# A change to a kernel

A Trainium2 kernel in raw Bass. Each change is traced through the code before it is run; then its result is given, and at the end why.

## The inputs

The reference program's inputs, by name, type and shape:

~~~text
x: float32 [1250, 512]
src: int32 [20000]
dst: int32 [20000]
edge_attr_4: float32 [20000, 4]
edge_attr_8: float32 [20000, 8]
L0_gnn_Wq: float32 [512, 512]
L0_gnn_Wk: float32 [512, 512]
L0_gnn_Wv: float32 [512, 512]
L0_gnn_Wo: float32 [512, 512]
L0_gnn_ln1_g: float32 [512]
L0_gnn_ln1_b: float32 [512]
L0_gnn_ln2_g: float32 [512]
L0_gnn_ln2_b: float32 [512]
L0_gnn_W1: float32 [512, 256]
L0_gnn_b1: float32 [256]
L0_gnn_W2: float32 [256, 512]
L0_gnn_b2: float32 [512]
L0_ffn_gate_w: float32 [8, 512]
L0_ffn_gate_b: float32 [8]
L0_ffn_w1: float32 [8, 512, 2048]
L0_ffn_b1: float32 [8, 2048]
L0_ffn_w2: float32 [8, 2048, 512]
L0_ffn_b2: float32 [8, 512]
L1_gnn_W_up0: float32 [128, 128]
L1_gnn_W_up1: float32 [128, 128]
L1_gnn_W_mlp1: float32 [8, 64]
L1_gnn_W_mlp2: float32 [64, 64]
L1_gnn_W_mlp3: float32 [64, 64]
L1_gnn_W_mlp4: float32 [64, 512]
L1_gnn_W_out0: float32 [256, 128]
L1_gnn_W_out1: float32 [256, 128]
L1_ffn_Wr_sp: float32 [512, 8]
L1_ffn_br_sp: float32 [8]
L1_ffn_Wr_fq: float32 [512, 8]
L1_ffn_br_fq: float32 [8]
L1_ffn_Ws1: float32 [512, 256]
L1_ffn_bs1: float32 [256]
L1_ffn_Ws2: float32 [256, 512]
L1_ffn_bs2: float32 [512]
L1_ffn_W1_sp: float32 [8, 512, 256]
L1_ffn_b1_sp: float32 [8, 256]
L1_ffn_W2_sp: float32 [8, 256, 512]
L1_ffn_b2_sp: float32 [8, 512]
L1_ffn_W1_fq: float32 [8, 512, 256]
L1_ffn_b1_fq: float32 [8, 256]
L1_ffn_W2_fq: float32 [8, 256, 512]
L1_ffn_b2_fq: float32 [8, 512]
~~~

## The kernel

This version passes the check below. Parts that the changes do not touch are left out, as marked.

~~~python
import math
from contextlib import ExitStack
import concourse.bass as bass
from concourse import mybir
F32 = mybir.dt.float32
F16 = mybir.dt.float16
F32R = mybir.dt.float32r
I32 = mybir.dt.int32
U32 = mybir.dt.uint32
ALU = mybir.AluOpType
ACT = mybir.ActivationFunctionType
X_AXIS = mybir.AxisListType.X
NODES, DIM, EDGES = 1250, 512, 20000
P = 125
# ... lines 15 to 21 stand in the diff
ECOLS = EMAIN + 1
FILLS = 4
BATCH = 16
GROUP = LANES * EPP
GROUPS = (EDGES + BLOCKS * (GROUP - 1)) // GROUP
GROUPS += GROUPS % 2
ETILES = GROUPS * EPP
SLOTS = ETILES * LANES
QUADS = -(-GROUPS // 4)
# ... lines 31 to 45 left out
TT1 = (NODES + EXPERTS * (LANES - 1)) // LANES
TT1 += TT1 % 2
ROWS1 = TT1 * LANES
# ... lines 49 to 51 left out
class Chain:
    def __init__(self, engine, done):
        self.engine, self.done, self.n = engine, done, 0
    def __call__(self, instruction):
        instruction.then_inc(self.done, 1)
        self.n += 1
        self.engine.wait_ge(self.done, self.n)
def gnn_moe_gnn_moe(nc, I, out):
# ... lines 60 to 91 left out
    with top:
        sb = tile_in(top)
        X = sb("X", [P, TILES, DIM])
        FT = sb("FT", [128, KC, NODES])
        ident = sb("ident", [128, 128])
        ones = sb("ones", [128, 128])
        before = sb("before", [128, 128])
        earlier = sb("earlier", [128, 128])
# ... lines 100 to 109 stand in the diff
                w_in = sems_in(st)("wq_in", "wk_in", "wv_in")
                consts, blanked, fill_ready, filled = sems_in(st)("consts_ready", "tails_blank", "fill_ready", "rec_filled")
                routed, rows_ready, totals, recs_ready, pos_ready = sems_in(st)(
                    "routed", "rows_ready", "totals_ready", "recs_ready", "positions_ready")
                scattered = sems_in(st)("recs_scattered0", "recs_scattered1")
                stats_done, root_done, applied, turned, turned_moved = sems_in(st)(
                    "ln_stats", "ln_root", "ln_applied", "x_turned", "turned_moved")
# ... lines 117 to 119 left out
                srcI, dstI = sb("srcI", [LANES, ECOLS], I32), sb("dstI", [LANES, ECOLS], I32)
                a4, a8 = sb("a4", [LANES, ECOLS, 4]), sb("a8", [LANES, ECOLS, 8])
                pos, recs = sb("pos", [LANES, ECOLS], I32), sb("recs", [LANES, ECOLS, REC])
                dstF, dst16, posF = sb("dstF", [LANES, ECOLS]), sb("dst16", [LANES, ECOLS], F16), sb("posF", [LANES, ECOLS])
                slotI, tileI = sb("slotI", [LANES, ECOLS], I32), sb("tileI", [LANES, ECOLS], I32)
                ge, oh, cum, again = (sb("ge", [LANES, BLOCKS + 1, ECOLS], F16), sb("oh", [LANES, BLOCKS, ECOLS], F16),
                                      sb("cum", [LANES, BLOCKS, ECOLS], F16), sb("again", [LANES, BLOCKS, ECOLS], F16))
# ... lines 127 to 132 stand in the diff
                EDGE_PARTS = [(0, 24), (24, 72), (72, ECOLS)]
                stats, mv = sb("stats", [P, TILES, 6]), sb("mv", [P, TILES, 2])
                root, rstd = sb("root", [P, TILES]), sb("rstd", [P, TILES])
                HT, QT = FT, sb("QT", [128, 2, NODES])
                W = [sb(f"Wqkv{i}", [128, KC, DIM]) for i in range(3)]
                ps = pb("ps", [128, 8, 512])
                TOTALS = (6, 7)
# ... lines 140 to 142 left out
                def main_part(ap):
                    return ap[0:EMAIN * LANES].rearrange("(p c) -> p c", p=LANES)
                def main_rows(ap):
                    return ap[0:EMAIN * LANES, :].rearrange("(p c) f -> p c f", p=LANES)
                with nc.Block() as block:
                    @block.sync
                    def _(sp):
                        sp.dma_start(dstI[:, 0:EMAIN], main_part(I["dst"])).then_inc(dst_in, 16)
                        sp.wait_ge(blanked, 1)
                        sp.dma_start(dstI[0:ETAIL, EMAIN:], I["dst"][EMAIN * LANES:].rearrange("(p c) -> p c", c=1)).then_inc(dst_in, 16)
                        sp.dma_start(srcI[:, 0:EMAIN], main_part(I["src"])).then_inc(src_in, 16)
                        sp.dma_start(srcI[0:ETAIL, EMAIN:], I["src"][EMAIN * LANES:].rearrange("(p c) -> p c", c=1)).then_inc(src_in, 16)
                        sp.wait_ge(fill_ready, 1)
                        whole = rec_dram.rearrange("(p c) w -> p c w", p=LANES)
# ... lines 157 to 159 left out
                        for tile, name in ((a4, "edge_attr_4"), (a8, "edge_attr_8")):
                            sp.dma_start(tile[:, 0:EMAIN, :], main_rows(I[name])).then_inc(attr_in, 16)
                            sp.dma_start(tile[0:ETAIL, EMAIN, :], I[name][EMAIN * LANES:, :]).then_inc(attr_in, 16)
# ... lines 163 to 174 left out
                    def _(pool):
                        nc.gpsimd.memset(srcI[:, EMAIN:], 0)
                        nc.gpsimd.memset(dstI[:, EMAIN:], -1)
                        nc.gpsimd.memset(a4[:, EMAIN, :], 0.0)
                        nc.gpsimd.memset(a8[:, EMAIN, :], 0.0).then_inc(blanked, 1)
                        nc.gpsimd.memset(ident[:], 0.0)
                        nc.gpsimd.memset(before[:], 0.0)
# ... lines 182 to 187 stand in the diff
                        pool.wait_ge(consts, 1)
                        nc.gpsimd.affine_select(out=before[:], in_=before[:], compare_op=ALU.is_ge, fill=1.0,
                                                base=0, pattern=[[-1, 128]], channel_multiplier=1)
                        nc.gpsimd.affine_select(out=ident[:], in_=ident[:], compare_op=ALU.not_equal, fill=1.0,
                                                base=0, pattern=[[-1, 128]], channel_multiplier=1)
                        nc.gpsimd.affine_select(out=earlier[:], in_=earlier[:], compare_op=ALU.is_ge, fill=1.0,
                                                base=0, pattern=[[1, 128]], channel_multiplier=-1).then_inc(consts, 1)
                        pool.wait_ge(filled, 16 * FILLS)
                        pool.wait_ge(recs_ready, 5)
                        for c in range(ECOLS):
# ... lines 198 to 200 left out
                            rows_of = LANES if c < EMAIN else ETAIL
                            batch = c // BATCH
                            if c % BATCH == 0 and batch >= 2:
                                pool.wait_ge(scattered[batch % 2], 16 * BATCH * (batch // 2))
# ... lines 205 to 207 left out
                        for b in range(2):
                            mine = sum(1 for c in range(ECOLS) if c // BATCH % 2 == b)
                            pool.wait_ge(scattered[b], 16 * mine)
                    @block.vector
                    def _(dve):
# ... lines 213 to 215 left out
                        nc.vector.memset(ge[:, BLOCKS, :], 0.0)
# ... lines 217 to 223 left out
                        for b in range(BLOCKS):
                            last = nc.vector.tensor_scalar(ge[:, b, :], dst16[:], float(P * (b // 2) + HALFB * (b % 2)), None, ALU.is_ge)
                        step(last)
                        step(nc.vector.tensor_tensor(oh[:], ge[:, 0:BLOCKS, :], ge[:, 1:BLOCKS + 1, :], ALU.subtract))
# ... lines 228 to 233 left out
                        step(nc.vector.tensor_scalar(gI[:], ps[:, TOTALS[1], 0:BLOCKS], float(GROUP - 1), None, ALU.add))
# ... lines 235 to 237 left out
                        step(nc.vector.tensor_tensor_scan(start[:], ones[:, 0:BLOCKS], grp[:], 0.0, ALU.mult, ALU.add))
                        step(nc.vector.tensor_tensor(start[:], start[:], grp[:], ALU.subtract))
                        step(nc.vector.scalar_tensor_tensor(out=base[:], in0=start[:], scalar=float(GROUP),
                                                            in1=ps[:, TOTALS[0], 0:BLOCKS], op0=ALU.mult, op1=ALU.add))
                        for c0, c1 in EDGE_PARTS:
                            mine, wide = slice(c0, c1), [LANES, BLOCKS, c1 - c0]
                            step(nc.vector.tensor_tensor(tmp[:, :, mine], cum[:, :, mine], base[:].unsqueeze(2).to_broadcast(wide), ALU.add))
# ... lines 245 to 247 left out
                            step(nc.vector.tensor_scalar(tileI[:, mine], slotI[:, mine], int(math.log2(LANES)), None, ALU.arith_shift_right))
                            step(nc.vector.tensor_scalar(slotI[:, mine], slotI[:, mine], LANES - 1, None, ALU.bitwise_and))
# ... lines 250 to 253 left out
                        for t in range(TILES):
                            last = nc.vector.bn_stats(stats[:, t, :], X[:, t, :])
                        step(last)
                        for t in range(TILES):
                            last = nc.vector.bn_aggr(mv[:, t, :], stats[:, t, :])
                        last.then_inc(stats_done, 1)
                        dve.wait_ge(root_done, 1)
                        step(nc.vector.reciprocal(rstd[:], root[:]))
# ... lines 262 to 268 stand in the diff
                                step(nc.vector.scalar_tensor_tensor(out=sums[:], in0=every, scalar=start[:, b:b + 1], in1=sums[:],
                                                                    op0=ALU.is_ge, op1=ALU.add))
                        nc.vector.memset(blockI[:, 0:1], 0)
                        step(nc.vector.tensor_tensor(blockI[:, 1:], odd[:], even[:], ALU.add))
                        step(nc.vector.tensor_scalar(turnI[:, 1:], blockI[:, 1:], 1.0, None, ALU.add))
                        step(nc.vector.memset(region4[:], 0))
                        step(nc.vector.tensor_scalar(region4[:, 0:GROUPS], blockI[:, 1:], REGIONS - 1, None, ALU.bitwise_and))
                        in_quad = region4[:].rearrange("p (q k) -> p q k", k=4)
                        step(nc.vector.tensor_copy(quadI[:], in_quad[:, :, 3]))
                        for k in (2, 1, 0):
                            step(nc.vector.scalar_tensor_tensor(out=quadI[:], in0=quadI[:], scalar=float(REGIONS), in1=in_quad[:, :, k],
                                                                op0=ALU.mult, op1=ALU.add))
                        step(nc.vector.tensor_scalar(even[:], even[:], float(P - HALFB), None, ALU.mult))
                        step(nc.vector.scalar_tensor_tensor(out=low[:], in0=odd[:], scalar=float(HALFB), in1=even[:],
                                                            op0=ALU.mult, op1=ALU.add))
                        step(nc.vector.tensor_tensor(grp[:], start[:], grp[:], ALU.add))
                        step(nc.vector.tensor_scalar(endI[:], grp[:], float(EPP), float(CRING), ALU.mult, ALU.add))
                        for m in range(KC * len(CHUNKS)):
# ... lines 287 to 289 left out
                            for half in range(2):
                                mine, others = slice(DK * half, DK * (half + 1)), slice(DK * (1 - half), DK * (2 - half))
                                last = nc.vector.tensor_tensor(KT[others, 2 * j + half, c0:c0 + cn], ps[mine, n % 8, 0:cn],
                                                               KT[mine, 2 * j + half, c0:c0 + cn].bitcast(F32), ALU.subtract)
                            last.then_inc(moved, 1)
                    @block.tensor
                    def _(pe):
                        pe.wait_ge(consts, 2)
                        pe.wait_ge(rows_ready, 1)
                        nc.tensor.matmul(ps[:, TOTALS[0], 0:BLOCKS], before[:], rows[:], start=True, stop=True)
                        nc.tensor.matmul(ps[:, TOTALS[1], 0:BLOCKS], ones[:], rows[:], start=True, stop=True).then_inc(totals, 1)
# ... lines 301 to 325 left out
                    def _(act):
# ... lines 327 to 336 left out
                        for n, (which, j, c0, cn) in enumerate(jobs):
# ... lines 338 to 343 left out
                            elif which == 1:
                                for half in range(2):
                                    mine = slice(DK * half, DK * (half + 1))
                                    nc.scalar.activation(KT[mine, 2 * j + half, c0:c0 + cn], ps[mine, n % 8, 0:cn], ACT.Copy
                                                         ).then_inc(upper_moved, 1)
                            else:
                                nc.scalar.activation(V[:, j, :], ps[:P, n % 8, :], ACT.Copy).then_inc(v_moved, 1)
# ... lines 351 to 424 left out
        def query_tiles(stack):
# ... lines 426 to 430 left out
            def stage(sp, i):
                if not isinstance(i, int) or i > 0:
# ... lines 433 to 436 left out
            def split(pool, i, par):
                pool.wait_ge(q_loaded, 32 * (i + 1))
                if not isinstance(i, int):
                    pool.wait_ge(tiles_scored, i - 1)
                    pool.sem_inc(tick, 1)
                nc.gpsimd.tensor_copy(QS[par][:, 0, :, 0:P], QF[:]).then_inc(upper_ready, 1)
                pool.wait_ge(upper_ready, 2 * i + 1)
                nc.gpsimd.tensor_tensor(QS[par][:, 1, :, 0:P], QF[:], QS[par][:, 0, :, 0:P].bitcast(F32),
                                        ALU.subtract).then_inc(upper_ready, 1)
# ... lines 446 to 452 stand in the diff
            with ExitStack() as st:
                sb, pb = tile_in(st), bank_in(st)
                RECS = sb("recs_in", [128, ETILES, REC])
                loaded, numbered, cleared, steps, hot, counted, logged, evicted, zeroed, tick = sems_in(st)(
                    "recs_loaded", "nodes_numbered", "cleared", "steps", "one_hots_ready", "counted", "logged",
                    "evicted", "zeroed", "tick")
                (granted,) = sems_in(st)("region_granted")
                nodes16 = sb("nodes16", [128, HALFN], F16)
                srcI, parityI = sb("srcI", [128, ETILES], I32), sb("parityI", [128, ETILES], I32)
                halfS, local, key16 = sb("halfS", [128, ETILES]), sb("local", [128, ETILES]), sb("key16", [128, GROUPS, EPP], F16)
# ... lines 463 to 465 left out
                def groups(engine, body):
                    with engine.Fori(0, GROUPS // AHEAD) as r:
                        for k in range(AHEAD):
                            body(AHEAD * r + k, k)
                    for g in range(GROUPS // AHEAD * AHEAD, GROUPS):
                        body(g, g % AHEAD)
                with nc.Block() as block:
                    @block.sync
                    def _(sp):
                        sp.dma_start(RECS[:], rec_dram.rearrange("(p c) w -> p c w", p=128)).then_inc(loaded, 16)
                        stage(sp, 0)
# ... lines 477 to 481 left out
                    def _(pool):
                        nc.gpsimd.memset(least[:], 2.0 ** -60)
                        nc.gpsimd.iota(nodes16[:], pattern=[[1, HALFN]], base=0, channel_multiplier=0,
                                       allow_small_or_imprecise_dtypes=True).then_inc(numbered, 1)
                        def grant(g, k):
                            turn = pool.value_load(turnI[0:1, bass.ds(g + 1, 1)], min_val=1, max_val=BLOCKS)
# ... lines 488 to 490 left out
                        split(pool, 0, 0)
                    @block.vector
                    def _(dve):
# ... lines 494 to 496 left out
                        nc.vector.tensor_tensor(local[:].rearrange("p (g t) -> p g t", t=EPP),
                                                RECS[:, :, 1].rearrange("p (g t) -> p g t", t=EPP),
                                                low[:].unsqueeze(2).to_broadcast([128, GROUPS, EPP]), ALU.subtract)
# ... lines 500 to 506 left out
                        def one_hots(g, k):
                            n = EPP * g
                            dve.wait_ge(granted, g + 1)
                            dve.sem_inc(tick, 1)
                            dve.wait_ge(counted, n + EPP)
                            nc.vector.tensor_tensor(ohD[:, EPP * k:EPP * (k + 1), :],
                                                    nodes16[:, 0:2 * HALFB].unsqueeze(1).to_broadcast([128, EPP, 2 * HALFB]),
                                                    key16[:, bass.ds(g, 1), :].rearrange("p a t -> p (a t)")
                                                    .unsqueeze(2).to_broadcast([128, EPP, 2 * HALFB]), ALU.is_equal)
                            for t in range(EPP):
                                last = nc.vector.tensor_scalar(ohS[:, EPP * k + t, :], nodes16[:], halfS[:, bass.ds(n + t, 1)],
                                                               None, ALU.is_equal)
                            last.then_inc(hot, 1)
                        groups(dve, one_hots)
                    @block.tensor
                    def _(pe):
                        pe.wait_ge(cleared, 1)
                        pe.sem_inc(counted, CRING)
                        def sums(g, k, regions):
                            region = ((regions >> (2 * k)) & (REGIONS - 1)) * REGION
                            pe.wait_ge(hot, g + 1)
                            pe.sem_inc(tick, 1)
                            for t in range(EPP):
                                slot = EPP * k + t
                                for c0, cn in PARTS:
                                    last = nc.tensor.matmul(ps[:, bass.ds(region + c0, cn)], ohD[:, slot, :],
                                                            ohS[:, slot, c0:c0 + cn], start=False, stop=False, skip_group_check=True)
                            last.then_inc(counted, EPP)
                        def regions_of(quad):
                            return pe.value_load(quadI[0:1, bass.ds(quad, 1)], min_val=0, max_val=REGIONS ** 4 - 1)
                        with pe.Fori(0, GROUPS // 4) as r:
                            regions = regions_of(r)
                            for k in range(4):
                                sums(4 * r + k, k, regions)
                        if GROUPS % 4:
                            regions = regions_of(GROUPS // 4)
                            for k in range(GROUPS % 4):
                                sums(GROUPS // 4 * 4 + k, k, regions)
                    @block.scalar
                    def _(act):
                        act.wait_ge(numbered, 1)
                        act.sem_inc(evicted, REGIONS)
                        for b in range(BLOCKS):
                            i, half = b // 2, b % 2
                            rows = HALFB if half == 0 else P - HALFB
                            first = REGION * (b % REGIONS)
                            if b < BLOCKS - 1:
                                end = act.value_load(endI[0:1, b:b + 1], min_val=CRING, max_val=ETILES + CRING)
# ... lines 555 to 557 left out
                            for odd in range(2):
                                nc.scalar.activation(LA[HALFB * half:HALFB * half + rows, i, odd:NODES:2],
                                                     ps[HALFB * odd:HALFB * odd + rows, first:first + HALFN], ACT.Ln,
                                                     bias=least[HALFB * odd:HALFB * odd + rows, :], scale=4.0).then_inc(logged, 1)
                            if b + REGIONS < BLOCKS:
# ... lines 563 to 565 left out
        def attend(KT, V, LA, T, QS, tiles_scored, q_split, stage, split):
            with ExitStack() as st:
# ... lines 568 to 572 left out
                S = sb("S", [P, 2, NODES])
# ... lines 574 to 587 left out
                with nc.Block() as block:
                    @block.sync
                    def _(sp):
                        stage(sp, 1)
                        with sp.Fori(1, TILES // 2) as r:
                            for par in range(2):
                                stage(sp, 2 * r + par)
                    @block.gpsimd
                    def _(pool):
                        split(pool, 1, 1)
                        with pool.Fori(1, TILES // 2) as r:
                            for par in range(2):
                                split(pool, 2 * r + par, par)
                    @block.tensor
                    def _(pe):
                        def scores(par, h, pairs):
                            if h == 0:
                                pe.wait_ge(q_split[par], pairs)
                            for c0, cn in CHUNKS:
                                for part in range(2):
                                    last = nc.tensor.matmul(score_ps[:P, c0:c0 + cn], QS[par][:, part, h, 0:P],
                                                            KT[:, h, c0:c0 + cn], start=part == 0, stop=part == 1)
# ... lines 610 to 619 left out
                        def values(par, q, part):
                            for s in range(TILES // 2 * part, TILES // 2 * (part + 1)):
                                for half in range(2):
                                    last = nc.tensor.matmul(out_ps[DK * half:DK * (half + 1), par, P * q:P * (q + 1)],
                                                            V[:, s, DK * (2 * q + half):DK * (2 * q + half + 1)],
# ... lines 625 to 628 left out
                        def spread_inverse(par, tiles):
                            pe.wait_ge(inverse, 3 * tiles)
# ... lines 631 to 661 left out
                        with pe.Fori(1, TILES // 2 - 1) as r:
# ... lines 663 to 669 left out
                    def _(dve):
                        def deepen(i):
                            nc.vector.scalar_tensor_tensor(out=LA[:, i, :], in0=LA[:, i, :], scalar=2.5e28, in1=LA[:, i, :],
                                                           op0=ALU.mult, op1=ALU.min).then_inc(deepened, 1)
                        def mask(n, par, h, pairs):
# ... lines 675 to 678 left out
                            nc.vector.tensor_tensor_reduce(
                                out=S[:, h % 2, :], in0=score_ps[:P, 0:NODES], in1=LA[:, 2 * pairs - 2 + par, :],
# ... lines 681 to 727 left out
                    def _(act):
# ... lines 729 to 757 left out
                        with act.Fori(1, TILES // 2 - 1) as r:
# ... lines 759 to 1045 left out
        def edge_layers(stack, inputs, banks):
# ... lines 1047 to 1054 left out
            def where(step):
                r, rest = divmod(step, 8)
                stage, x = divmod(rest, 2)
                batch = 2 * r + x
                cols = 64 * min(8, ETILES - 8 * batch)
                return r, stage, x, batch, cols
            def on_pe(pe, step):
                r, stage, x, batch, cols = where(step)
# ... lines 1063 to 1066 left out
                if 4 * r + stage > 0:
                    pe.wait_ge(out[x], 4 * r + stage)
                if stage == 0:
                    tiles = cols // 64
                    last = nc.tensor.transpose(banks[x][0:REC * tiles, 0:128],
                                               RECS[:, 8 * batch:8 * batch + tiles, :].rearrange("p t w -> p (t w)"), ident[:])
                elif stage == 1:
# ... lines 1074 to 1077 left out
                else:
                    src = (h1, h2)[stage - 2]
                    last = nc.tensor.matmul(banks[x][:, 0:cols], W[stage - 1][:], src[:, x, 0:cols], start=True, stop=True)
                last.then_inc(done[x], 1)
            def on_act(act, step):
                r, stage, x, batch, cols = where(step)
                if batch >= ECHUNKS:
                    return
                act.wait_ge(done[x], 4 * r + stage + 1)
                if stage == 0:
                    used = REC * cols // 64
                    nc.scalar.activation(fT[0:used, x, :], banks[x][0:used, 0:128], ACT.Copy).then_inc(out[x], 1)
                else:
                    if stage == 3 and batch >= 4:
                        act.wait_ge(stored[batch % 4], 16 * (batch // 4))
                    dst = (h1[:, x, 0:cols], h2[:, x, 0:cols], h3[:, batch % 4, 0:cols])[stage - 1]
                    nc.scalar.activation(dst, banks[x][:, 0:cols], ACT.Silu, scale=scales[stage - 1]).then_inc(out[x], 1)
# ... lines 1095 to 1102 left out
        def place_choices(N, best, bestI, weight, slot_in, slot_out, sync_work, edges):
            with ExitStack() as st:
# ... lines 1105 to 1121 left out
                base, node, nodeF = (sb("base", [P, TILES, 2]), sb("node", [P, TILES, 2], I32),
# ... lines 1123 to 1130 left out
                with nc.Block() as block:
# ... lines 1132 to 1138 left out
                    def _(pool):
# ... lines 1140 to 1144 left out
                        nc.gpsimd.iota(node[:], pattern=[[P, TILES], [NODES, 2]], base=EXPERTS * ROWS0,
                                       channel_multiplier=1).then_inc(numbered, 1)
                        pool.wait_ge(bases_ready, 1)
                        for t in range(TILES):
# ... lines 1149 to 1153 left out
                            step(nc.gpsimd.tensor_tensor(mine, mine, base[:, t, :], ALU.add))
# ... lines 1155 to 1163 left out
                    def _(dve):
# ... lines 1165 to 1168 left out
                        e8 = count[:P, 0:EXPERTS].unsqueeze(1).to_broadcast(wide)
# ... lines 1170 to 1184 left out
                        step(nc.vector.scalar_tensor_tensor(out=base[:], in0=idxF[:], scalar=float(ROWS0), in1=nodeF[:],
# ... lines 1186 to 1301 left out
        def experts0(first):
            with ExitStack() as st:
# ... lines 1304 to 1323 left out
                with nc.Block() as block:
# ... lines 1325 to 1335 left out
                    def _(sp):
# ... lines 1337 to 1340 left out
                        with sp.Fori(0, EXPERTS // 2 - 1) as r:
# ... lines 1342 to 1357 left out
                    def _(pool):
# ... lines 1359 to 1365 left out
                        with pool.Fori(0, EXPERTS // 2 - 1) as r:
# ... lines 1367 to 1370 left out
                    def _(pe):
# ... lines 1372 to 1377 left out
                        def turn(r, b):
                            e = 2 * r + b
                            pe.wait_ge(x_loaded[b], 32 * (r + 1))
                            for c in range(2):
                                if not (isinstance(r, int) and e == 0):
# ... lines 1383 to 1424 left out
                        with pe.Fori(1, PAIRS - 1) as r:
# ... lines 1426 to 1431 left out
                    def _(act):
# ... lines 1433 to 1448 left out
                        with act.Fori(0, EXPERTS - 1) as e:
# ... lines 1450 to 1453 left out
                    def _(dve):
                        dve.sem_inc(y_free, 2)
                        dve.wait_ge(b_ready, 2)
                        with dve.Fori(0, EXPERTS // 2) as r:
# ... lines 1458 to 1467 left out
        def send_rows(stack, picks):
# ... lines 1469 to 1500 left out
            def all_stored(engine):
                engine.wait_ge(stored, 32 * TILES)
# ... lines 1503 to 1561 left out
                        nc.vector.bn_aggr(mv[:, t, :], st6[:, t, :]).then_inc(stats_done, 1)
                        between(t)
                        dve.wait_ge(root_done, t + 1)
                        step(nc.vector.reciprocal(rstd[:, t:t + 1], root[:, t:t + 1]))
                        nc.vector.scalar_tensor_tensor(out=shift[:, t:t + 1], in0=mv[:, t, 0:1], scalar=-1.0,
                                                       in1=rstd[:, t:t + 1], op0=ALU.mult, op1=ALU.mult).then_inc(scaled, 1)
            return load, first_added, store, fetch, all_stored, on_pe, on_act, on_dve
        def messages(MSG, picks):
            BATCH = 8
            FULL, REST = ETILES // BATCH, ETILES % BATCH
            OHY = 4
            with ExitStack() as st:
                sb, pb = tile_in(st), bank_in(st)
                RECS = sb("RECS", [128, ETILES, REC])
                (recs_loaded,) = sems_in(st)("recs_loaded")
                arrived = sems_in(st)(*[f"rows_arrived{t}" for t in range(BATCH)])
                h3_in = sems_in(st)("hidden_in0", "hidden_in1")
                (w_loaded, w_scaled, cleared, local, weighed, products, summed, taken, idx_ready, numbered, one_hots, weighted,
                 tick) = sems_in(st)(
                    "w4_loaded", "w4_scaled", "sums_cleared", "locals_ready", "edge_weights_done", "products_ready", "tile_summed",
# ... lines 1582 to 1584 left out
                srcI = sb("srcI", [128, ETILES], I32)
                local_dst = sb("local_dst", [128, GROUPS + BATCH // EPP, EPP])
                idx = sb("idx", [128, 2, BATCH], I32)
                rows = sb("rows", [128, BATCH, DIM])
                lane = sb("lane", [128, HALFB])
                oh, ohy = sb("oh", [128, 2, BATCH, HALFB]), sb("ohy", [128, OHY, 4, HALFB])
                prod = sb("prod", [128, 2, 8, MUL])
                acc, w_ps = pb("acc", [128, 2, 512]), pb("w_ps", [128, 4, 512])
                load_mix, first_added, store_rows, fetch_rows, rows_stored, mix_on_pe, mix_on_act, mix_on_dve = send_rows(st, picks)
                def rounds(engine, body):
                    with engine.Fori(0, FULL // 2) as r:
                        for par in range(2):
                            body(2 * r + par, par, BATCH)
                    for g in range(FULL // 2 * 2, FULL):
                        body(g, g % 2, BATCH)
                    if REST:
                        body(FULL, FULL % 2, REST)
                with nc.Block() as block:
                    @block.sync
                    def _(sp):
                        load_mix(sp)
                        first_added(sp)
                        sp.dma_start(RECS[:], rec_dram.rearrange("(p c) w -> p c w", p=128)).then_inc(recs_loaded, 16)
                        for half in range(2):
                            sp.dma_start(W4[EHID * half:EHID * (half + 1), :], I["L1_gnn_W_mlp4"]).then_inc(w_loaded, 16)
                        for c in range(ECHUNKS):
                            if c == 2:
                                store_rows(sp)
                            if c >= 2:
                                sp.wait_ge(weighed, BATCH // 2 * (c - 1))
                            cols = 64 * min(BATCH, ETILES - BATCH * c)
                            sp.dma_start(h3[:, c % 2, 0:cols], h3_dram[:, 512 * c:512 * c + cols]).then_inc(h3_in[c % 2], 16)
                    @block.gpsimd
                    def _(pool):
                        nc.gpsimd.iota(lane[:], pattern=[[1, HALFB]], base=0, channel_multiplier=0,
                                       allow_small_or_imprecise_dtypes=True).then_inc(numbered, 1)
                        pool.sem_inc(products, BATCH)
# ... lines 1622 to 1624 left out
                        def gather(g, par, tiles):
                            nc.gpsimd.tensor_copy(idx[:, par, 0:tiles], srcI[:, bass.ds(BATCH * g, tiles)]).then_inc(idx_ready, 1)
                            pool.wait_ge(idx_ready, g + 2)
                            pool.sem_inc(tick, 1)
                            for t in range(tiles):
                                pool.wait_ge(products, BATCH * g + t + 1)
# ... lines 1631 to 1637 left out
                    def _(pe):
                        def weigh(g, par, pair):
                            if pair == 0:
                                pe.wait_ge(h3_in[par], 16 * (g // 2 + 1) if isinstance(g, int) else 8 * g + 16 - 8 * par)
                            pe.wait_ge(products, BATCH * g + 2 * pair + BATCH - 2)
# ... lines 1643 to 1647 left out
                        def sum_tile(t):
                            first, last_of = t % EPP == 0, t % EPP == EPP - 1
                            bank, ohs, pr = t // EPP % 2, ohy[:, t % OHY], prod[:, t % 2]
# ... lines 1651 to 1663 left out
                        pe.wait_ge(w_loaded, 32)
                        pe.wait_ge(w_scaled, 2)
                        weigh(0, 0, 0)
                        def work(g, par, tiles):
                            for t in range(tiles):
                                n = BATCH * g + t
                                if t % 2 == 0:
                                    pair = t // 2 + 1
                                    if pair < tiles // 2:
                                        weigh(g, par, pair)
                                    elif tiles == BATCH:
                                        weigh(g + 1, 1 - par, 0)
                                pe.wait_ge(products, n + 1 + BATCH)
                                pe.wait_ge(weighted, n + 1 + BATCH)
                                if t % EPP == 0:
                                    pe.wait_ge(taken, BATCH // EPP * g + t // EPP + 1)
                                sum_tile(t)
                        rounds(pe, work)
                    @block.scalar
                    def _(act):
                        def work(g, par, tiles):
                            act.wait_ge(one_hots, g + 1)
                            act.sem_inc(tick, 1)
                            for t in range(tiles):
                                act.wait_ge(summed, BATCH * g + t + 1 + BATCH - OHY)
                                act.sem_inc(tick, 1)
                                for i in range(4):
                                    last = nc.scalar.activation(ohy[:, t % OHY, i, :], oh[:, par, t, :], ACT.Copy,
                                                                scale=RECS[:, bass.ds(BATCH * g + t, 1), 4 + i])
# ... lines 1693 to 1697 left out
                    def _(dve):
                        def take_sums(g1, bank):
                            block = dve.value_load(blockI[0:1, bass.ds(g1, 1)], min_val=0, max_val=BLOCKS - 1)
                            dve.wait_ge(summed, EPP * g1 + BATCH)
                            dve.wait_ge(taken, g1 + 1)
                            sums = MSG[:, bass.ds(block, 1), :].rearrange("p a n -> p (a n)")
                            nc.vector.tensor_tensor(sums, sums, acc[:, bank, :], ALU.add).then_inc(taken, 1)
                        def mark(batch, par, tiles):
                            wide = [128, tiles, HALFB]
                            dst = local_dst[:, bass.ds(BATCH // EPP * batch, tiles // EPP), :].rearrange("p g t -> p (g t)")
                            nc.vector.tensor_tensor(oh[:, par, 0:tiles], lane[:].unsqueeze(1).to_broadcast(wide),
                                                    dst.unsqueeze(2).to_broadcast(wide), ALU.is_equal).then_inc(one_hots, 1)
# ... lines 1710 to 1712 left out
                        def between(t):
                            if t < (BLOCKS - FIRST) // CLEAR:
                                nc.vector.memset(MSG[:, FIRST + CLEAR * t:FIRST + CLEAR * (t + 1), :], 0.0).then_inc(cleared, 1)
                            elif t == BLOCKS // CLEAR - 1:
                                dve.wait_ge(recs_loaded, 16)
                                nc.vector.tensor_copy(srcI[:], RECS[:, :, 0]).then_inc(idx_ready, 1)
                                nc.vector.memset(local_dst[:, GROUPS:, :], -1.0)
                                nc.vector.tensor_tensor(local_dst[:, 0:GROUPS], RECS[:, :, 1].rearrange("p (g t) -> p g t", t=EPP),
                                                        low[:].unsqueeze(2).to_broadcast([128, GROUPS, EPP]), ALU.subtract
                                                        ).then_inc(local, 1)
                            elif t == BLOCKS // CLEAR:
# ... lines 1724 to 1728 left out
                            elif t == BLOCKS // CLEAR + 1:
                                dve.wait_ge(numbered, 1)
                                dve.wait_ge(local, 1)
                                mark(0, 0, BATCH)
                        mix_on_dve(dve, between)
                        dve.wait_ge(cleared, (BLOCKS - FIRST) // CLEAR)
                        dve.sem_inc(summed, BATCH)
                        dve.sem_inc(weighted, BATCH)
                        dve.sem_inc(taken, 1)
                        def work(g, par, tiles):
                            for t in range(tiles):
                                n = BATCH * g + t
                                dve.wait_ge(summed, n + BATCH - 1)
                                dve.wait_ge(weighed, BATCH // 2 * g + t // 2 + 1)
                                dve.wait_ge(arrived[t], 16 * (g + 1))
                                pr = prod[:, t % 2, :, :]
                                w = w_ps[:, t % 4, :].rearrange("p (b c) -> p b c", c=MUL)
                                s = rows[:, t, :].rearrange("p (b c) -> p b c", c=MUL)
                                nc.vector.tensor_tensor(pr[:, 0:2, :], w[:, 0:2, :], s[:, 0:1, :].to_broadcast([128, 2, MUL]), ALU.mult)
                                nc.vector.tensor_tensor(pr[:, 2:8, :].rearrange("p (a m) c -> p a m c", a=2),
                                                        w[:, 2:4, :].unsqueeze(2).to_broadcast([128, 2, 3, MUL]),
                                                        s[:, 1:4, :].unsqueeze(1).to_broadcast([128, 2, 3, MUL]), ALU.mult
                                                        ).then_inc(products, 1)
                                if t == 0 and tiles == BATCH:
                                    dve.wait_ge(weighted, BATCH * g + BATCH)
                                    if isinstance(g, int) and g + 1 == FULL:
                                        mark(g + 1, 1 - par, REST)
                                    else:
                                        mark(g + 1, 1 - par, BATCH)
                                if t % EPP == EPP - 1:
                                    take_sums(BATCH // EPP * g + t // EPP, (t // EPP + 1) % 2)
                        rounds(dve, work)
                        take_sums(GROUPS, (GROUPS - 1) % 2)
        def tail(MSG, N, top_of, slots, expertI, load_bank, load_biases):
            BOTH = 2 * EXPERTS
            parts = ((0, 4), (4, 8), (8, TILES))
            wide = [P, 2 * TILES, EXPERTS]
            with ExitStack() as st:
                sb, pb = tile_in(st), bank_in(st)
# ... lines 1768 to 1789 left out
                grp, gI, start = sb("grp", [P, BOTH]), sb("gI", [P, BOTH], I32), sb("start", [P, BOTH])
# ... lines 1791 to 1798 left out
                with nc.Block() as block:
# ... lines 1800 to 1815 left out
                    def _(pool):
# ... lines 1817 to 1821 left out
                        nc.gpsimd.iota(rev[:], pattern=[[-1, EXPERTS]], base=EXPERTS, channel_multiplier=0,
                                       allow_small_or_imprecise_dtypes=True).then_inc(reversed_ready, 1)
# ... lines 1824 to 1978 left out
                    def _(dve):
# ... lines 1980 to 2029 left out
                        step(nc.vector.tensor_scalar(gI[:], cum[:, :, TILES - 1], float(LANES - 1), None, ALU.add))
                        step(nc.vector.tensor_scalar(gI[:], gI[:], int(math.log2(LANES)), None, ALU.arith_shift_right))
# ... lines 2032 to 2034 left out
                        step(nc.vector.tensor_scalar(grp[:], start[:], float(LANES), None, ALU.mult))
# ... lines 2036 to 2041 left out
                        for b in range(2):
                            tile_wide = [P, TT1, EXPERTS - 1]
                            last = nc.vector.tensor_tensor(
                                at_least[:, b], count[:P, 0:TT1].unsqueeze(2).to_broadcast(tile_wide),
# ... lines 2046 to 2085 left out
        def experts1(expertI, first, space, N_rows, slots_of_second, biases, picks, result):
# ... lines 2087 to 2090 left out
            with ExitStack() as st:
                sb, pb = tile_in(st), bank_in(st)
                UP = EXPERTS * KC * FF1
                spare = BLOCKS * DIM - UP
# ... lines 2095 to 2115 left out
                with nc.Block() as block:
                    def expert_of(engine, n):
                        return engine.value_load(expertI[0:1, n:n + 1], min_val=0, max_val=EXPERTS - 1)
                    @block.sync
                    def _(sp):
                        def rows_of(n):
# ... lines 2122 to 2125 left out
                            rows = slice((n % TT1) * LANES, (n % TT1 + 1) * LANES)
# ... lines 2127 to 2152 left out
                    def _(pool):
# ... lines 2154 to 2157 left out
                        for n in range(N):
                            rows = slice((n % TT1) * LANES, (n % TT1 + 1) * LANES)
# ... lines 2160 to 2271 left out
                                    dve.wait_ge(arrived[t % 2], 16 * (t // 2 + 1))
                                    add(0, t, got[:P, t % 2, :])
                        dve.wait_ge(added, TILES)
                        for t in range(TILES):
                            dve.wait_ge(last_in[t % RING], 16 * (t // RING + 1))
                            add(1, t, xe[t % RING][:P, :])
        whole_x = I["x"].rearrange("(t p) d -> p t d", p=P)
# ... lines 2279 to 2288 stand in the diff
            best, bestI = sb1("best", [P, TILES, 8]), sb1("bestI", [P, TILES, 8], U32)
            weight = sb1("weight", [P, TILES, 2])
            slot_in, slot_out = sb1("slot_in", [P, TILES, 2], I32), sb1("slot_out", [128, TILES, 2], I32)
            with ExitStack() as first:
                weights_of_first, load_first_weights = first_weights(first)
                with ExitStack() as routing:
                    sb2 = tile_in(routing)
# ... lines 2296 to 2301 left out
            MSG = sb1("MSG", [128, BLOCKS, DIM])
            messages(MSG, [(yout0, lambda t, c=c: slot_out[:, t, c:c + 1], lambda t, c=c: weight[:, t, c:c + 1]) for c in range(2)])
            with ExitStack() as ffn:
                sb2 = tile_in(ffn)
                first_bank, load_first_bank = bank_weights(ffn, BANKS[0])
                top_of, slots = sb2("top_of", [P, 2 * TILES]), sb2("slots", [128, 2 * TILES], I32)
                expertI = sb2("expertI", [P, 2 * TT1], I32)
# ... lines 2309 to 2335 left out
~~~

## The check

Each version is built for the chip and then run in the instruction-level simulator with its race detector on. The run must end, and the outputs must be finite and agree with the reference within bounds. A version can fail by a data race, a semaphore race, a deadlock, NaN or inf, wrong values, a read of memory that it has not written, or a refusal by the build. The simulator fills memory that was never written with NaN and refuses most reads of bytes that still belong to an earlier tile. The race detector takes semaphore waits and drains, with what follows from them, as order. Queue order serves between TensorE's matmuls and transposes, except in the row-tile case below; on another engine it does not order a compute instruction's write after an earlier compute instruction's read, whatever the distance. It also counts as data races, when nothing orders them, two engines on one PSUM bank and 32-partition quadrant, reads included; two matmuls from different row tiles of one tiling mode into one bank and quadrant; and two Pool instructions in which different Q7 cores both read or both write the same 16 partitions, the cores being counted from each operand's start partition. A wait on an engine's compute instruction covers its earlier compute instructions. Most reads of SBUF or PSUM bytes last written under another tensor's name are refused, padding included.

## Change 1, to the kernel above

~~~diff
--- before.py
+++ after.py
@@ -15,7 +15,7 @@
 TILES = NODES // P
 KC = DIM // 128
 HEADS, DK = 8, 64
-LANES, EPP = 128, 2
+LANES, EPP = 128, 1
 HALFB, BLOCKS, REGIONS, REGION, CRING = 64, 2 * TILES, 4, 1024, 8
 EMAIN = EDGES // LANES
 ETAIL = EDGES - EMAIN * LANES
@@ -100,10 +100,9 @@
         zeros = sb("zeros", [128, DIM])
         count = sb("count", [128, 128])
         tiny = sb("tiny", [128, 1])
-        blockI, turnI = (sb(n, [128, GROUPS + 1], I32) for n in ("blockI", "turnI"))
-        quadI = sb("quadI", [128, QUADS], I32)
-        endI, low = sb("endI", [128, BLOCKS], I32), sb("low", [128, GROUPS])
-        def front(KT, V):
+        blockI = sb("blockI", [128, GROUPS + 1], I32)
+        low = sb("low", [128, GROUPS])
+        def front(KT, V, turnI, quadI, endI):
             with ExitStack() as st:
                 sb, pb = tile_in(st), bank_in(st)
                 dst_in, src_in, attr_in, x_in = sems_in(st)("dst_in", "src_in", "attr_in", "x_in")
@@ -127,6 +126,7 @@
                 tmp = sb("tmp", [LANES, BLOCKS, ECOLS])
                 rows, base, grp = sb("rows", [LANES, BLOCKS]), sb("base", [LANES, BLOCKS]), sb("grp", [LANES, BLOCKS])
                 gI, start = sb("gI", [LANES, BLOCKS], I32), sb("start", [LANES, BLOCKS])
+                numbers = sb("numbers", [LANES, GROUPS])
                 odd, even = sb("odd", [LANES, GROUPS]), sb("even", [LANES, GROUPS])
                 region4 = sb("region4", [LANES, 4 * QUADS], I32)
                 fill = sb("fill", [LANES, ETILES // FILLS, REC])
@@ -182,6 +182,8 @@
                         nc.gpsimd.memset(earlier[:], 0.0)
                         nc.gpsimd.memset(ones[:], 1.0)
                         nc.gpsimd.memset(tiny[:], EPS)
+                        nc.gpsimd.iota(numbers[:], pattern=[[1, GROUPS]], base=0, channel_multiplier=0,
+                                       allow_small_or_imprecise_dtypes=True)
                         nc.gpsimd.iota(count[:], pattern=[[1, 128]], base=0, channel_multiplier=0,
                                        allow_small_or_imprecise_dtypes=True)
                         nc.gpsimd.memset(zeros[:], 0.0).then_inc(consts, 1)
@@ -262,7 +264,7 @@
                         for t in range(TILES):
                             nc.vector.tensor_scalar(X[:, t, :], X[:, t, :], mv[:, t, 0:1], rstd[:, t:t + 1],
                                                     ALU.subtract, ALU.mult).then_inc(applied, 1)
-                        every = count[:, 0:GROUPS]
+                        every = numbers[:]
                         for sums, first in ((odd, 1), (even, 2)):
                             step(nc.vector.tensor_scalar(sums[:], every, start[:, first:first + 1], None, ALU.is_ge))
                             for b in range(first + 2, BLOCKS, 2):
@@ -446,7 +448,7 @@
                 pool.wait_ge(upper_ready, 2 * i + 2)
                 pool.sem_inc(q_split[par], 1)
             return QS, tiles_scored, q_split, stage, split
-        def count_edges(LA, stage, split):
+        def count_edges(LA, stage, split, turnI, quadI, endI):
             HALFN = NODES // 2
             PARTS = [(0, 512), (512, HALFN - 512)]
             AHEAD = CRING // EPP
@@ -2279,10 +2281,12 @@
         with ExitStack() as attention:
             sb1 = tile_in(attention)
             KT, V = sb1("KT", [128, HEADS, NODES], F32R), sb1("V", [P, TILES, DIM])
-            front(KT, V)
+            turnI, quadI = sb1("turnI", [128, GROUPS + 1], I32), sb1("quadI", [128, QUADS], I32)
+            endI = sb1("endI", [128, BLOCKS], I32)
+            front(KT, V, turnI, quadI, endI)
             LA = sb1("LA", [P, TILES, NODES])
             QS, tiles_scored, q_split, stage, split = query_tiles(attention)
-            count_edges(LA, stage, split)
+            count_edges(LA, stage, split, turnI, quadI, endI)
             attend(KT, V, LA, FT, QS, tiles_scored, q_split, stage, split)
         with ExitStack() as moe:
             sb1 = tile_in(moe)
~~~

### Trace

1. Hunks in order.
 - EPP goes from 2 to 1, which changes GROUP, GROUPS, ETILES, SLOTS, QUADS, AHEAD and every EPP index.
 - turnI, quadI and endI leave the top stack. blockI and low stay, and front takes the three as arguments.
 - A new SBUF tile `numbers` [128, GROUPS] is added in front.
 - Pool gains an iota into `numbers`.
 - `every` becomes `numbers[:]` instead of `count[:, 0:GROUPS]`.
 - count_edges takes the three tiles.
 - The attention stack allocates turnI, quadI and endI after KT and V and passes them on.

2. Constants. GROUP = 128·1 = 128. GROUPS = (20000 + 20·127)//128 = 22540//128 = 176, already even. ETILES = 176, SLOTS = 22528, QUADS = 44. The old values were GROUP 256, GROUPS 98, ETILES 196 and QUADS 25. FILLS = 4 divides 176 (44 columns per fill). Enough groups exist: the sum over 20 blocks of ceil(n/128) is at most 176.

3. Is `numbers` necessary and legal? `count` has 128 columns and 176 are needed, so the old slice would overrun; the new tile covers them. The iota is a Pool write to SBUF in fp32 with values up to 175, exact. It stands before `nc.gpsimd.memset(zeros[:], 0.0).then_inc(consts, 1)`, and a wait on that increment covers it. DVE's wait on consts is in left-out lines. PE waits `consts, 2` before the totals matmul, and the DVE arithmetic on `ps[:, TOTALS...]` needs totals, so DVE's read of `numbers` follows through that chain. It is the same tile under one name, and no other writer is printed.

4. Moved tiles. turnI[:, 1:] is written by `tensor_scalar(turnI[:, 1:], blockI[:, 1:], ...)`, and grant reads g + 1, from 1 to 176, inside 177 columns. quadI [128, 44] is written whole by the copy from `in_quad[:, :, 3]`; region4 has 176 columns. PE reads quads 0 to 43. endI is written from grp, and the printed reads use b up to 18 of 20. All three live in the attention stack, which encloses front and count_edges. Nothing is amiss.

5. Count ring, DVE side. AHEAD = CRING // EPP = 8. `groups` runs Fori(0, 22) with k in 0..7 and body(8r + k, k); the remainder is empty. In one_hots the slot is `EPP * k` = g % 8. The wait is `counted, n + EPP` = g + 1. PE first adds CRING = 8, then 1 per group, so g + 1 means group g − 8 is finished. DVE group 0 writes slot 0 (needs 1), group 4 writes slot 4 (needs 5), group 8 writes slot 0 (needs 9: group 0 done), and group 175 writes slot 7 (needs 176).

6. Count ring, PE side. `with pe.Fori(0, GROUPS // 4)` runs 44 trips with `for k in range(4): sums(4 * r + k, k, regions)`. In sums, `slot = EPP * k + t` = k, so the slot is g % 4. Do the two agree? Before, AHEAD was 4 and both used g % 4 with two slots each. Now group 4 on PE reads slot 0, where DVE put group 4 in slot 4. Slots 4 to 7 are never read.

7. Is it a race or only stale data? PE group 4 waits `hot, g + 1` = 5 and reads ohD[:, 0, :] and ohS[:, 0, ...]. DVE group 8 writes ohD slot 0 after counted ≥ 9, which only PE group 0 gives. For PE group 4's read to precede that write, counted would have to reach 13. For the write to precede the read, hot would have to reach 9. Neither wait is there.

8. Could `granted` supply the order? DVE group 8 waits granted ≥ 9. Grant's value is the block turn, and its wait lines are left out. The visible names are turnI and evicted, and evicted starts at REGIONS = 4. Groups 0 to 8 lie in the first blocks (about 8 groups each), so turn is 1 or 2. Nothing printed ties such a grant to PE group 4. `tick` is incremented and not waited on in the printed lines. So the pair is unordered: a DVE write against a TensorE read of the same SBUF bytes. The Trainium skill's overview says the engines run in parallel and unsynced access to the same memory is a hazard. Even on a lucky schedule the counts are wrong, since group 4 is summed from group 0's or group 8's one-hots.

9. Region selection. `regions >> (2 * k)` with k in 0..3 and quads of four groups stays consistent; only the slot is wrong.

10. edge_layers. ETILES/8 = 22 whole batches, so cols is 512 in each. A step with batch ≥ ECHUNKS returns on ACT; the PE guard is left out.

11. messages. FULL = 22 and REST = 0, so rounds is Fori(0, 11) and nothing after. In PE work the last trip is g = 21, par = 1. At t = 6, pair = 4 is not below 4, so `elif tiles == BATCH: weigh(g + 1, 1 - par, 0)` calls weigh(22, 0, 0). It waits `h3_in[0]` ≥ 8·22 + 16 − 0 = 192. SP loads chunks 0 to 21; the even ones number 11, giving 176. The wait is never met, so PE hangs. Before, FULL = 24: weigh(24, 0, 0) wanted 208, and 13 even chunks gave 208. This is a second fault, later in the program.

12. The rest of messages. mark(22) reads local_dst columns 176 to 183 of 184, which are filled with −1. take_sums at n uses bank (t + 1) % 2, the bank of group n − 1. PE group n waits taken ≥ n + 1, which take_sums(n − 1) gives. Consistent for EPP = 1. SBUF growth is small and the total cannot be formed from the printed parts.

13. Weighing. The h3 wait would hang any run that reaches messages. count_edges runs earlier, and there the ring mismatch leaves ohD and ohS slot 0 written for group 8 with no order to PE's read for group 4. The detector looks at order rather than luck, so that is met first. Wrong edge counts and the later hang rank behind it. The forecast is a data race in count_edges.

Verdict before the run: it fails with a data race (chance of passing: 2 in 100).

### Result

The version failed with a data race.

~~~text
RaceCondition: Single-core race (core 0)
WRITE(ohD) without proper synchronization with prior op READ(ohD) which is PE instruction #188, but this WRITE is only synchronized with PE instructions through #180.
Prior Instruction I-1601 :  PE Matmult out=[dt.float32@ps_2_set:R[PE_tmp_1599][[4096, 128], [1, 113]]] in=[dt.float16@ohS_set+512:[[5000, 128], [1, 113]], dt.float16@ohD_set:[[1024, 128], [1, 128]]] start_tensor_calc=False stop_tensor_calc=False tile_size=(128, 128) tile_position=(0, 0)  update:S[counted]++1
Current Instruction I-1443 : DVE TensorTensor out=[dt.float16@ohD_set:[[1024, 128], [1, 128]]] in=[dt.float16@nodes16_set:[[625, 128], [1, 128]], dt.float16@key16_set:R[DVE_tmp_1446][[176, 128], [1, 1], [0, 128]]] op=AluOpType.is_equal 
~~~

## Trying a fix

Steps 5 to 7: the DVE write to ohD is group 8's, covered through PE #180 (group 0); #188, eight matmuls later, is group 4's read of slot 0. AHEAD = 8, PE's four: CRING = 4 supplies both ring and wait. Step 11's phantom weigh(22) is mended too.

~~~diff
--- before.py
+++ after.py
@@ -17,5 +17,5 @@
 HEADS, DK = 8, 64
 LANES, EPP = 128, 1
-HALFB, BLOCKS, REGIONS, REGION, CRING = 64, 2 * TILES, 4, 1024, 8
+HALFB, BLOCKS, REGIONS, REGION, CRING = 64, 2 * TILES, 4, 1024, 4
 EMAIN = EDGES // LANES
 ETAIL = EDGES - EMAIN * LANES
@@ -1595,8 +1595,8 @@
                 load_mix, first_added, store_rows, fetch_rows, rows_stored, mix_on_pe, mix_on_act, mix_on_dve = send_rows(st, picks)
                 def rounds(engine, body):
-                    with engine.Fori(0, FULL // 2) as r:
+                    with engine.Fori(0, (FULL - 1) // 2) as r:
                         for par in range(2):
                             body(2 * r + par, par, BATCH)
-                    for g in range(FULL // 2 * 2, FULL):
+                    for g in range((FULL - 1) // 2 * 2, FULL):
                         body(g, g % 2, BATCH)
                     if REST:
@@ -1674,5 +1674,5 @@
                                     if pair < tiles // 2:
                                         weigh(g, par, pair)
-                                    elif tiles == BATCH:
+                                    elif tiles == BATCH and (REST or not isinstance(g, int) or g + 1 < FULL):
                                         weigh(g + 1, 1 - par, 0)
                                 pe.wait_ge(products, n + 1 + BATCH)
@@ -1755,5 +1755,6 @@
                                     dve.wait_ge(weighted, BATCH * g + BATCH)
                                     if isinstance(g, int) and g + 1 == FULL:
-                                        mark(g + 1, 1 - par, REST)
+                                        if REST:
+                                            mark(g + 1, 1 - par, REST)
                                     else:
                                         mark(g + 1, 1 - par, BATCH)
~~~

With CRING = 4 DVE uses slots g % 4 as PE does, and counted at g + 1 means group g - 4 is finished; endI shifts by the same symbol. Peeling batches 20 and 21 lets PE skip weigh(22) and DVE an empty mark, so h3_in never exceeds 176. The risk is left-out code: another use of CRING, the edge layers with 22 batches, or a body that mishandles an integer g. These weigh less than the two recounted faults. Chance of passing: 77 in 100.

The patched version passed the check.

The pass bears out both mends together; neither was run alone, nor was the patched version run on a chip. Reading #188 as group 4, "eight matmuls later", takes # to count matmuls; the message names no group. The patch cures the fault by making the ring four groups deep again, now with one slot for each group where there were two. It gives up run-ahead: DVE may lead PE by four one-tile groups where eight were open. The other place to mend is PE's loop of four.

## Why change 1 failed

The rule is the checker's, stated in the message: a write must be synchronised with the earlier read of the same bytes. With EPP = 2, AHEAD was 4, equal to PE's literal four, and that protected these lines. The Trainium skill's architecture overview calls unsynced concurrent access to the same memory by parallel engines a real hazard, and by the code PE group 4 would sum another group's one-hots anyway. For step 11 the rule is that a wait must not ask for more than its producers give; a nonzero REST had kept the prefetch real.

The trace in hindsight. The forecast was right. Steps 5 to 7 decided it: DVE at g % 8, PE at g % 4, counted at 9 where 13 was needed.

Step 8 leaned on the left-out wait in `grant` and on an estimate, "about 8 groups each" (176 / 20 = 8.8). The message settles that doubt, since nothing ordered the pair.

The second fault in step 11 recounts correctly: `weigh(22, 0, 0)` wants 8·22 + 16 = 192, while 11 even chunks give 176. It assumes 22 chunks, as the line that sets ECHUNKS is not printed. That hang was never run, because the race came first. The patched version no longer makes the call.

To carry over. When a constant that sizes a ring changes, compute the slot index separately on the writing and the reading engine for one group past the old depth. A loop with a literal count, here 4, may have matched the ring only at the old value.
